# A change to a kernel

A Trainium2 kernel in Tile for eight cores. Each change is traced through the code before it is run; then its result is given, and at the end why.

## The inputs

From the reference program:

~~~python
kernel_name = 'mk_adj_resnorm_d2_adj_1024_38a92d'
def setup_float32(seed: int = 0):
    np.random.seed(seed)
    _w = jnp.asarray
    def _rec_inputs():
        import jax
        import jax.numpy as jnp
        _gk = jax.random.key(0)
        x = -0.0003929 + 0.9999 * jax.random.normal(jax.random.fold_in(_gk, 1), (32, 512, 1024), jnp.float32)
        _w = (1.0 + jnp.arange(512, dtype=jnp.float32)) ** -0.5
        _w = _w / _w.mean()
        _pij = jnp.clip(0.0625 * _w[:, None] * _w[None, :], 0.0, 1.0)
        _a = jax.random.uniform(jax.random.fold_in(_gk, 2), (512, 512)) < _pij
        _a = jnp.logical_or(_a, jnp.swapaxes(_a, -1, -2))
        _a = jnp.logical_or(_a, jnp.eye(512, dtype=bool))
        _af = _a.astype(jnp.float32)
        _af = _af * jax.random.uniform(jax.random.fold_in(_gk, 3), (512, 512), jnp.float32, 0.05, 0.198159)
        adj = _af
        return x, adj
    x, adj = _rec_inputs()
    def _L0_gnn_setup():
        import jax, jax.numpy as jnp
        import numpy as np
        NEG_SLOPE = 0.01
        key = jax.random.key(0)
        k1, k2, k3, k4, k5 = jax.random.split(key, 5)
        B, C, N, O = (32, 512, 1024, 512)
        x = jax.random.normal(k1, (B, C, N), dtype=jnp.float32)
        wq = jax.random.normal(k2, (C,), dtype=jnp.float32) * (1.0 / np.sqrt(C))
        wk = jax.random.normal(k3, (C,), dtype=jnp.float32) * (1.0 / np.sqrt(C))
        wm = jax.random.normal(k4, (O, C), dtype=jnp.float32) * (1.0 / np.sqrt(C))
        bm = jax.random.normal(k5, (O,), dtype=jnp.float32) * 0.01
        return {'x': x, 'wq': wq, 'wk': wk, 'wm': wm, 'bm': bm}
    _L0_gnn_all = _L0_gnn_setup()
    _L0_gnn_in = {k: v for k, v in _L0_gnn_all.items() if k in ('wq', 'wk', 'bm', )}
    del _L0_gnn_all
    def _L1_gnn_setup():
        import jax, jax.numpy as jnp
        import numpy as np
        DIM = 199
        K_HOP = 3
        def _khop_support(n, k):
            A = np.eye(n, dtype=np.float64)
            idx = np.arange(n)
            A[idx, (idx + 1) % n] = 1.0
            A[(idx + 1) % n, idx] = 1.0
            S = np.linalg.matrix_power(A, k)
            return (S > 0).astype(np.float32)
        key = jax.random.key(0)
        kx, kk = jax.random.split(key)
        batch, n, f = (256, DIM, 1024)
        x = jax.random.normal(kx, (batch, n, f), dtype=jnp.float32)
        support = jnp.asarray(_khop_support(n, K_HOP))
        limit = float(np.sqrt(6.0 / (n + n)))
        kernel = jax.random.uniform(kk, (n, n), minval=-limit, maxval=limit, dtype=jnp.float32)
        bias = jnp.zeros((f,), dtype=jnp.float32)
        return {'x': x, 'support': support, 'kernel': kernel, 'bias': bias}
    _L1_gnn_all = _L1_gnn_setup()
    _L1_gnn_in = {k: v for k, v in _L1_gnn_all.items() if k in ('bias', )}
    del _L1_gnn_all
    return {
        "x": x,
        "adj": adj,
        "L0_gnn_wq": _L0_gnn_in["wq"],
        "L0_gnn_wk": _L0_gnn_in["wk"],
        "L0_gnn_bm": _L0_gnn_in["bm"],
        "L1_gnn_bias": _L1_gnn_in["bias"],
    }
def setup_inputs():
    return {k: jnp.asarray(v).astype(jnp.bfloat16) for k, v in setup_float32(0).items()}
~~~

## The kernel

This version passes the check below.

~~~python
import contextlib
import concourse.bass as bass
import concourse.tile as tile
from concourse import mybir
from concourse.libnrt import (
    PhysicalAddress,
    get_dma_mask_from_physical,
    logical_to_physical_core_id,
)
from concourse.masks import make_identity
BF = mybir.dt.bfloat16
F32 = mybir.dt.float32
ALU = mybir.AluOpType
ACTF = mybir.ActivationFunctionType
AX = mybir.AxisListType
ET = mybir.EngineType
P = 128
NB = 4
C = 512
N = 1024
CT = C // P
NT = N // P
S = 3
EPS = 1e-5
SLOPE = 0.01
def input_shard_spec():
    return {"x": (("core_a", "core_b", "hbm"), None, None)}
def kernel(tc, ins, outs):
    nc = tc.nc
    x, adj = ins["x"], ins["adj"]
    wq, wk, bm, bias = ins["L0_gnn_wq"], ins["L0_gnn_wk"], ins["L0_gnn_bm"], ins["L1_gnn_bias"]
    out = outs[0]
    with (
        tc.tile_pool(name="const", bufs=1) as const,
        tc.tile_pool(name="xp", bufs=1) as xp,
        tc.tile_pool(name="wk", bufs=2) as wp,
        tc.tile_pool(name="one", bufs=1) as op,
        tc.tile_pool(name="small", bufs=4) as sp,
        tc.tile_pool(name="psb", bufs=3, space=bass.MemoryType.PSUM) as psb,
        tc.tile_pool(name="psy", bufs=2, space=bass.MemoryType.PSUM) as psy,
        tc.tile_pool(name="rx", bufs=1) as rx,
        contextlib.ExitStack() as stack,
    ):
        slots = [rx.tile([P, 7, N], BF, name=f"slot{i}") for i in range(S)]
        cc = stack.enter_context(
            tc.collective(replica_groups=[list(range(8))], shared_outs=[t[:] for t in slots], sems=2 * S)
        )
        arrived, freed = cc.sems[:S], cc.sems[S:]
        nc.scalar.preload_act_table_set("natural_log_exp_and_others")
        xs = [xp.tile([P, CT, N], BF, name=f"x{b}") for b in range(NB)]
        adj_sb = const.tile([P, CT, C], BF, name="adj_sb")
        rows = const.tile([12, P], BF, name="rows")
        bias_bf = const.tile([P, N], BF, name="bias_bf")
        nc.sync.dma_start(out=adj_sb[:], in_=adj[:, :].rearrange("(t p) m -> p t m", p=P))
        nc.scalar.dma_start(out=rows[0:4, :], in_=wq[:].rearrange("(t p) -> t p", p=P))
        nc.scalar.dma_start(out=rows[4:8, :], in_=wk[:].rearrange("(t p) -> t p", p=P))
        nc.scalar.dma_start(out=rows[8:12, :], in_=bm[:].rearrange("(t p) -> t p", p=P))
        for b in range(NB):
            nc.sync.dma_start(out=xs[b][:], in_=x[b].rearrange("(t p) n -> p t n", p=P))
        nc.scalar.dma_start(out=bias_bf[:], in_=bias[:].partition_broadcast(P))
        epst = const.tile([P, 1], F32, name="epst")
        nc.vector.memset(epst[:], EPS)
        ident = const.tile([P, P], BF, name="ident")
        make_identity(nc, ident[:])
        wmT = const.tile([P, CT, C], BF, name="wmT")
        for t in range(CT):
            pt = psy.tile([P, C], BF, name="pt", tag="y")
            for o in range(CT):
                nc.tensor.transpose(pt[:, o * P:(o + 1) * P], adj_sb[:, o, t * P:(t + 1) * P], ident[:])
            nc.vector.tensor_copy(wmT[:, t, :], pt[:])
        vt = psy.tile([P, 12], BF, name="vt", tag="y")
        nc.tensor.transpose(vt[:], rows[:], ident[0:12, 0:12])
        wqk = const.tile([P, CT, 2], BF, name="wqk")
        nc.vector.tensor_copy(wqk[:].rearrange("p t j -> p j t"), vt[:, 0:8].rearrange("p (j t) -> p j t", j=2))
        nbm = const.tile([P, CT], F32, name="nbm")
        nc.vector.tensor_scalar(nbm[:], vt[:, 8:12], -1.0, None, ALU.mult)
        w2 = const.tile([P, CT, C], BF, name="w2")
        for t in range(CT):
            nc.vector.tensor_tensor(w2[:, t, :], adj_sb[:, t, :], adj_sb[:, t, :], ALU.mult)
            blk = w2[:, t, t * P:(t + 1) * P]
            nc.vector.tensor_tensor(blk, blk, ident[:], ALU.add)
        ys, wts, dinv, x1s, zst = {}, {}, {}, {}, {}
        def y_stage(b, nts):
            if b not in ys:
                ys[b] = (
                    wp.tile([P, NT, C], BF, name="y"),
                    psy.tile([P, NT, 2], F32, name="qk", tag="qk", bufs=1) if False else None,
                )
            yt = ys[b][0]
            for j in nts:
                py = psy.tile([P, C], F32, name="py", tag="y")
                for t in range(CT):
                    nc.tensor.matmul(py[:], lhsT=xs[b][:, t, j * P:(j + 1) * P], rhs=wmT[:, t, :],
                                     start=(t == 0), stop=(t == CT - 1))
                nc.scalar.activation(yt[:, j, :], py[:], ACTF.Copy, scale=bcol[b][:, j:j + 1])
        bcol, acol, abrow = {}, {}, {}
        def qk_stage(b):
            pq = psy.tile([P, NT, 2], F32, name="pq", tag="y")
            for j in range(NT):
                for t in range(CT):
                    nc.tensor.matmul(pq[:, j, :], lhsT=xs[b][:, t, j * P:(j + 1) * P], rhs=wqk[:, t, :],
                                     start=(t == 0), stop=(t == CT - 1))
            qk = sp.tile([P, NT, 2], F32, name="qk")
            nc.vector.tensor_copy(qk[:], pq[:])
            q, k = qk[:, :, 0], qk[:, :, 1]
            qm = sp.tile([P, 1], BF, name="qm")
            nc.vector.reduce_max(qm[:], q, AX.X)
            pm = psy.tile([P, P], F32, name="pm", tag="y")
            nc.tensor.matmul(pm[:], lhsT=qm[:, 0:1].to_broadcast([P, P]), rhs=ident[:], start=True, stop=True)
            qmax = sp.tile([P, 1], F32, name="qmax")
            nc.vector.reduce_max(qmax[:], pm[:], AX.X)
            s = sp.tile([P, NT], F32, name="s")
            nc.vector.tensor_scalar(s[:], q, qmax[:, 0:1], None, ALU.subtract)
            tp = sp.tile([P, 2, NT], F32, name="tp")
            nc.vector.tensor_scalar(tp[:, 0, :], k, qmax[:, 0:1], 0.0, ALU.add, ALU.min)
            nc.vector.tensor_scalar(tp[:, 1, :], k, qmax[:, 0:1], 0.0, ALU.add, ALU.max)
            ac = sp.tile([P, NT], F32, name="ac")
            bc = sp.tile([P, NT], F32, name="bc")
            nc.scalar.activation(ac[:], s[:], ACTF.Exp, scale=1.0 - SLOPE)
            nc.scalar.activation(bc[:], s[:], ACTF.Exp, scale=SLOPE)
            ab = sp.tile([P, 2, NT], BF, name="ab")
            nc.scalar.activation(ab[:, 0, :], tp[:, 0, :], ACTF.Exp, scale=1.0 - SLOPE)
            nc.scalar.activation(ab[:, 1, :], tp[:, 1, :], ACTF.Exp, scale=-(1.0 - SLOPE))
            bcb = sp.tile([P, NT], BF, name="bcb")
            nc.vector.tensor_copy(bcb[:], bc[:])
            AB = wp.tile([P, 2, N], BF, name="AB")
            for h in range(2):
                pb = psb.tile([P, N], F32, name="pb", tag="big")
                for j in range(NT):
                    nc.tensor.matmul(pb[:, j * P:(j + 1) * P], lhsT=ab[:, h, j:j + 1].to_broadcast([P, P]),
                                     rhs=ident[:], start=True, stop=True)
                nc.scalar.copy(AB[:, h, :], pb[:])
            bcol[b], acol[b], abrow[b] = bc, ac, (AB, bcb)
        def w_stage(b):
            AB, _ = abrow[b]
            wt = wp.tile([P, NT, N], BF, name="wt")
            for j in range(NT):
                nc.vector.tensor_scalar(wt[:, j, :], AB[:, 0, :], acol[b][:, j:j + 1], None, ALU.mult)
                nc.vector.tensor_tensor(wt[:, j, :], wt[:, j, :], AB[:, 1, :], ALU.max)
            wts[b] = wt
        ones32 = const.tile([P, P], BF, name="ones32")
        nc.vector.memset(ones32[:], 1.0 / 32.0)
        def d_stage(b):
            _, bcb = abrow[b]
            pd = psb.tile([P, N], F32, name="pd", tag="big")
            for h in range(2):
                for j in range(NT):
                    g = 32 * (j % 4)
                    nc.tensor.matmul(pd[g:g + 32, h * 512:(h + 1) * 512], lhsT=bcb[:, j:j + 1].to_broadcast([P, 32]),
                                     rhs=wts[b][:, j, h * 512:(h + 1) * 512], start=(j < 4), stop=(j >= 4),
                                     tile_position=(0, g))
            db = op.tile([P, N], BF, name="db")
            nc.scalar.copy(db[:], pd[:])
            pe = psb.tile([P, N], F32, name="pe", tag="big")
            for h in range(2):
                nc.tensor.matmul(pe[:, h * 512:(h + 1) * 512], lhsT=ones32[:], rhs=db[:, h * 512:(h + 1) * 512],
                                 start=True, stop=True)
            di = wp.tile([P, N], F32, name="di")
            nc.scalar.activation(di[:], pe[:], ACTF.Ln)
            nc.scalar.activation(di[:], di[:], ACTF.Exp, scale=-1.0)
            dinv[b] = di
        def ln_tail(src, sm, dst, on_act):
            nm = sp.tile([P, 1], F32, name="nm")
            nc.vector.tensor_scalar(nm[:], sm[:], -1.0 / N, None, ALU.mult)
            junk = wp.tile([P, N], BF, name="junk")
            sq = sp.tile([P, 1], F32, name="sq")
            nc.scalar.activation(junk[:], src, ACTF.Square, bias=nm[:, 0:1], accum_out=sq[:])
            rs = sp.tile([P, 1], F32, name="rs")
            nc.scalar.activation(rs[:], sq[:], ACTF.Ln, scale=1.0 / N, bias=epst[:, 0:1])
            nc.scalar.activation(rs[:], rs[:], ACTF.Exp, scale=-0.5)
            if on_act:
                nb = sp.tile([P, 1], F32, name="nb")
                nc.vector.tensor_tensor(nb[:], nm[:], rs[:], ALU.mult)
                nc.scalar.activation(dst, src, ACTF.Identity, bias=nb[:, 0:1], scale=rs[:, 0:1])
            else:
                nc.vector.tensor_scalar(dst, src, nm[:, 0:1], rs[:, 0:1], ALU.add, ALU.mult)
        def agg_stage(b, t):
            pa = psb.tile([P, N], F32, name="pa", tag="big")
            for h in range(2):
                for j in range(NT):
                    nc.tensor.matmul(pa[:, h * 512:(h + 1) * 512], lhsT=ys[b][0][:, j, t * P:(t + 1) * P],
                                     rhs=wts[b][:, j, h * 512:(h + 1) * 512], start=(j == 0), stop=(j == NT - 1))
            z = wp.tile([P, N], F32, name="z")
            nc.vector.tensor_tensor(z[:], pa[:], dinv[b][:], ALU.mult)
            zs = sp.tile([P, 1], F32, name="zs")
            nc.vector.scalar_tensor_tensor(z[:], z[:], nbm[:, t:t + 1], xs[b][:, t, :], ALU.max, ALU.add,
                                           accum_out=zs[:])
            if b not in x1s:
                x1s[b] = wp.tile([P, CT, N], BF, name="x1")
            ln_tail(z[:], zs, x1s[b][:, t, :], True)
        def out_stage(b, t):
            po = psb.tile([P, N], F32, name="po", tag="big")
            for h in range(2):
                for j in range(CT):
                    nc.tensor.matmul(po[:, h * 512:(h + 1) * 512], lhsT=w2[:, j, t * P:(t + 1) * P],
                                     rhs=x1s[b][:, j, h * 512:(h + 1) * 512], start=(j == 0), stop=(j == CT - 1))
            u = wp.tile([P, N], F32, name="u")
            us = sp.tile([P, 1], F32, name="us")
            nc.vector.scalar_tensor_tensor(u[:], po[:], 1.0, bias_bf[:], ALU.mult, ALU.add, accum_out=us[:])
            ln_tail(u[:], us, xs[b][:, t, :], False)
        order = contextlib.ExitStack()
        order.enter_context(tc.manual_schedule(engines={ET.PE}))
        qk_stage(0)
        w_stage(0)
        y_stage(0, range(NT))
        for b in range(NB):
            if b + 1 < NB:
                qk_stage(b + 1)
            d_stage(b)
            for t in range(CT):
                agg_stage(b, t)
                if b >= 1:
                    out_stage(b - 1, t)
                if b + 1 < NB:
                    y_stage(b + 1, range(2 * t, 2 * t + 2))
                if t == 0 and b + 1 < NB:
                    w_stage(b + 1)
        for t in range(CT):
            out_stage(NB - 1, t)
        order.close()
        K = NB * CT
        ov = out.rearrange("(r b) c n -> b c r n", b=NB)
        for arm in tc.SwitchCoreId([ET.Pool, ET.SP], n=256):
            rank = arm.logical % 8
            base = arm.logical - rank
            peers = [
                PhysicalAddress.from_phys(logical_to_physical_core_id(base + r, arm.node_id_4), node_id=arm.node_id_4)
                for r in range(8)
            ]
            if rank:
                dst = peers[0]
                mask = get_dma_mask_from_physical(arm.pa.phys, dst.phys)
                for k in range(K):
                    b, t = divmod(k, CT)
                    s = k % S
                    if k >= S:
                        cc.wait_inc(freed[s], 1, block_collective=True)
                    cc.remote_dma(slots[s][:, rank - 1, :], xs[b][:, t, :], remote_sem=arrived[s],
                                  pid=dst.pnc, routing_id=dst.rid, dma_engine_mask=mask)
            else:
                total = sum(get_dma_mask_from_physical(p.phys, arm.pa.phys).bit_count() for p in peers[1:])
                cc.wait_entry_barrier(synchronizes=[t[:] for t in slots])
                for k in range(K):
                    b, t = divmod(k, CT)
                    s = k % S
                    rows_ = slice(t * P, (t + 1) * P)
                    nc.sync.dma_start(out=ov[b, rows_, 0, :], in_=xs[b][:, t, :])
                    cc.wait_inc(arrived[s], total, acquire=[slots[s][:]])
                    nc.sync.dma_start(out=ov[b, rows_, 1:8, :], in_=slots[s][:])
                    if k + S < K:
                        for p in peers[1:]:
                            m = get_dma_mask_from_physical(arm.pa.phys, p.phys)
                            cc.remote_sem_update(freed[s], pid=p.pnc, routing_id=p.rid, dma_engine_mask=m & -m,
                                                 release=[slots[s][:]])
~~~

## The check

Each version is built for the chip and then run in the instruction-level simulator with its race detector on. The run must end, and the outputs must be finite and agree with the reference within bounds. A version can fail by a data race, a semaphore race, a deadlock, NaN or inf, wrong values, a read of memory that it has not written, or a refusal by the build. The simulator fills memory that was never written with NaN and refuses most reads of bytes that still belong to an earlier tile. Tile gives a tile its slot at its first write; tiles of one tag take their slots in the order in which the code first writes them, while other ready work may be reordered; a deadlock over slots is found when the kernel is built.

## Change 1, to the kernel above

~~~diff
--- before.py
+++ after.py
@@ -220,6 +220,8 @@
         order.close()
         K = NB * CT
         ov = out.rearrange("(r b) c n -> b c r n", b=NB)
+        order2 = contextlib.ExitStack()
+        order2.enter_context(tc.manual_schedule(engines={ET.SP, ET.Pool}))
         for arm in tc.SwitchCoreId([ET.Pool, ET.SP], n=256):
             rank = arm.logical % 8
             base = arm.logical - rank
@@ -248,7 +250,5 @@
                     cc.wait_inc(arrived[s], total, acquire=[slots[s][:]])
                     nc.sync.dma_start(out=ov[b, rows_, 1:8, :], in_=slots[s][:])
                     if k + S < K:
-                        for p in peers[1:]:
-                            m = get_dma_mask_from_physical(arm.pa.phys, p.phys)
-                            cc.remote_sem_update(freed[s], pid=p.pnc, routing_id=p.rid, dma_engine_mask=m & -m,
-                                                 release=[slots[s][:]])
+                        cc.remote_sem_update_broadcast(freed[s], release=[slots[s][:]])
+        order2.close()
~~~

### Trace

1. The diff, hunk by hunk.
 - Hunk 1 opens `tc.manual_schedule(engines={ET.SP, ET.Pool})` as `order2` before the `SwitchCoreId` loop. It touches no buffer, only the order of two engines.
 - Hunk 2 removes the loop `for p in peers[1:]` with its mask and its seven `cc.remote_sem_update(freed[s], ...)` calls. It puts one `cc.remote_sem_update_broadcast(freed[s], release=[slots[s][:]])` in their place and closes `order2` after the loop. It touches `freed[0..2]` and the release of `slots[0..2]`.

2. Names: `order2` is defined before use and closed once. `peers` is still built in every arm and still feeds `dst` and `total`. `m` has no other reader. `order.close()` comes before `order2` opens, so the PE context and the new one do not overlap.

3. Counts on `freed`. K = 4·4 = 16 and S = 3. Rank 0 frees when `k + S < K`, so k = 0..12, 13 times. A peer waits when `k >= S`, so k = 3..15, also 13 times. For slot 0 the frees are at k = 0, 3, 6, 9, 12 and the waits at 3, 6, 9, 12, 15. Slot 1 has frees at 1, 4, 7, 10 and waits at 4, 7, 10, 13; slot 2 has four of each, ending with a wait at 14. One increment per peer and call meets every `wait_inc(freed[s], 1)`. The old mask `m & -m` kept one engine, hence one increment; the broadcast takes no mask, and its lines are left out.

4. Can two increments of `freed[0]` meet one wait? The free at k = 3 follows `cc.wait_inc(arrived[0], total)` for k = 3. That total needs the send from each of seven peers, and each peer issues that send only after its wait on the free from k = 0. So the second increment cannot reach a peer before the first was consumed. The middle trip k = 9 and the last free, k = 12, repeat this.

5. Does slot reuse remain ordered? At k = 0 rank 0 waits for `arrived[0]`, then reads with `nc.sync.dma_start(out=ov[b, rows_, 1:8, :], in_=slots[s][:])`. Issue on SP is not completion: the Trainium skill states that only the full completion increment shows that a DMA has finished. The broadcast carries the same `release=[slots[s][:]]` as each removed call, which ties the signal to that read. The waits removed with the loop are therefore carried by the new call.

6. Which cores does the broadcast reach? The collective is `replica_groups=[list(range(8))]`, which names the eight cores. If rank 0 is included, its own `freed` rises to 5, 4 and 4. The rank 0 arm contains no `cc.wait_inc` on `freed`, only on `arrived`, so no wait there can be met wrongly. Whether a leftover value matters at the end is not shown.

7. Could the broadcast need a matching call on the peers? The peer arm has only `wait_inc` and `remote_dma`. The removed updates were one-sided as well; nothing printed requires a partner for the new one.

8. Can a fixed order on SP and Pool close a cycle? Rank 0, k = 0: the own-row DMA needs `xs[0][:, 0, :]` from `out_stage(0, 0)`; then the wait on `arrived[0]`, the slot DMA, and the broadcast. A peer at k = 0, 1, 2 sends without waiting, and at k = 3 needs the free from k = 0, which precedes any wait of rank 0 for k = 3. `out_stage` writes tiles in the order (b, t), the same order as k. At k = 15 rank 0 needs sends released by the free of k = 12, already issued. No cycle forms.

9. Do earlier SP and Pool instructions fall under the new order? The `xs` loads and `make_identity` are traced before `order2` opens, and no compute reads a slot or waits on the switch. Output DMAs only read `xs`, after its last write.

10. Space and operands: no tile, shape or PSUM bank changes. Instruction count falls from 91 updates to 13.

11. Weighing. Counts match, and the release stays on the read it guards. The riskiest new access is the peer's overwrite of `slots[s]` at k + 3, closed by `release=[slots[s][:]]` together with `cc.wait_inc(freed[s], 1, block_collective=True)`. What remains is the unseen body of the broadcast: its increment, and its effect on rank 0. The forecast is a pass, with a semaphore fault as the main alternative.

Verdict before the run: it passes the check (chance of passing: 62 in 100).

### Result

The version failed with a semaphore race.

~~~text
concourse.bass_interp.WorkerRaceCondition: Worker process crashed during simulation: 2 (exit code 1), 3 (exit code 1), 4 (exit code 1), 5 (exit code 1), 6 (exit code 1), 7 (exit code 1), 8 (exit code 1)
Worker 2 raised bass_rust.SemaphoreRace: Pool (I-1897) waits for semaphore $104 collective_3_88 >= 1, which can be met part-way through core 0 (I-1836) (incremented it to 2): on hardware the wait may pass before all of it has landed.
(The other workers' errors are in this exception's `raised`, and on stderr.)
~~~

## Trying a fix

Worker 2 reports its own Pool wait, I-1897, for $104 >= 1. Core 0's I-1836 takes that semaphore to 2, so the wait can pass part-way through one signal. The wait fits `cc.wait_inc(freed[s], 1, block_collective=True)`; I-1836 is likely the first `cc.remote_sem_update_broadcast(freed[s], ...)`. That line of the change set it off: the removed calls added 1 per peer through `m & -m`, while the broadcast apparently adds 2. Each peer must count 2 per free: 10, 8 and 8 over the three slots. The broadcast likely reaches core 0 too, whose arm announces nothing on `freed`, so the join pads its count beside real increments. Core 0 must announce 2 after each broadcast. Restoring the single updates would undo the change instead.

~~~diff
--- before.py
+++ after.py
@@ -237,5 +237,5 @@
                     s = k % S
                     if k >= S:
-                        cc.wait_inc(freed[s], 1, block_collective=True)
+                        cc.wait_inc(freed[s], 2, block_collective=True)
                     cc.remote_dma(slots[s][:, rank - 1, :], xs[b][:, t, :], remote_sem=arrived[s],
                                   pid=dst.pnc, routing_id=dst.rid, dma_engine_mask=mask)
@@ -252,3 +252,4 @@
                     if k + S < K:
                         cc.remote_sem_update_broadcast(freed[s], release=[slots[s][:]])
+                        cc.wait_inc(freed[s], 2, block_collective=True)
         order2.close()
~~~

Each peer wait now counts the whole signal, and the next signal on that slot follows the peer's send, hence its wait. Both arms announce 10, 8 and 8 on `freed`, so no padding meets core 0's own increments. The new wait depends only on the broadcast before it, so no cycle arises. The risk is that the broadcast skips core 0, which would deadlock there, or adds a count other than 2. The evidence favours a pass. Chance of passing: 82 in 100.

The patched version passed the check.

The run confirms a count of 2 per broadcast and that core 0 receives its own share; both were guesses at left-out lines. It does not show that "Core 0 must announce 2 after each broadcast", nor was the patched version run on a chip. The patch cures the miscount and keeps the broadcast. With `block_collective=True` the added wait runs on Pool and holds rank 0's later signals; whether the announcement alone would do was not tried.

## Why change 1 failed

A wait must not be satisfiable inside one update from another core; the rule comes from the message. Before the change, `m & -m` gave each peer one increment per free, equal to the wait.

The miscount also carries over, because each `wait_inc` adds to the expected total. For slot 0 the free at k = 0 already covers the waits at k = 3 and k = 6, before the free of k = 3. This follows from the code and was not run past the first report.

On a chip the first early pass alone would be harmless if `release=` holds back both increments, but the leftover count lets a fast peer send k = 6 into slot 0 while rank 0 has not finished with k = 3, so a run could be harmed.

The trace in hindsight. Step 3 went wrong: "One increment per peer and call meets every `wait_inc(freed[s], 1)`." It noted that the mask had fixed the count at one and that the broadcast takes no mask, then kept the one anyway. The removed `m & -m`, beside `total` summing `bit_count()`, showed that increments follow the engines used; the amount per broadcast had to be established before the wait was matched.

Step 4 rests on that figure. With 2 per broadcast its alternation argument fails, and so does the slot order of step 5: `release=` guards each signal, yet the peer need not wait for the right one.

Step 6 gave rank 0 totals of 5, 4 and 4; with the sender included, as the patched run bears out, they are 10, 8 and 8. It also set aside increments that no wait on rank 0 announced, which the patched version does announce. It looked only at the waits inside the arm: the join pads rank 0's count up to the peers' total, and every announced count is waited for at the end of the kernel. Step 11 repeated the error of step 3 in "Counts match", and it called the overwrite at k + 3 closed by a wait for 1, which does not keep later reuse in order. Step 11 did name the unseen increment as what remained. The 91 updates against 13 of step 10 are right.

To carry over. When a masked point-to-point semaphore update is replaced by a broadcast, establish how much one call adds to each receiver, the sender included, and match every `wait_inc` to that amount; a surplus of one also meets the next wait early.
